# A change to a kernel

A Trainium2 kernel in raw Bass. Each change is traced through the code before it is run; then its result is given, and at the end why.

## The inputs

From the reference program:

~~~python
kernel_name = 'mk_sandwich_d1_jaxref_r4_3f0395'
_drawn_inputs = setup_inputs
def setup_inputs(seed: int=0):
    np.random.seed(seed)
    _w = jnp.asarray
    def _L0_attn_setup():
        import jax, jax.numpy as jnp
        import numpy as np
        D_MODEL = 256
        N_HEADS = 16
        D_HEAD = D_MODEL // N_HEADS
        SCALE = 1.0 / np.sqrt(D_HEAD).astype(np.float32)
        def _feature_map(x):
            return jax.nn.elu(x) + 1.0
        key = jax.random.key(seed)
        ks = jax.random.split(key, 7)
        b, s = (4, 512)
        w = 1.0 / np.sqrt(D_MODEL).astype(np.float32)
        return {'x': jax.random.normal(ks[0], (b, s, D_MODEL), dtype=jnp.float32), 'Wq': jax.random.normal(ks[1], (D_MODEL, D_MODEL), dtype=jnp.float32) * w, 'Wk': jax.random.normal(ks[2], (D_MODEL, D_MODEL), dtype=jnp.float32) * w, 'Wv': jax.random.normal(ks[3], (D_MODEL, D_MODEL), dtype=jnp.float32) * w, 'Wo': jax.random.normal(ks[4], (D_MODEL, D_MODEL), dtype=jnp.float32) * w, 'Wg': jax.random.normal(ks[5], (N_HEADS, D_MODEL), dtype=jnp.float32) * w, 'bg': jax.random.normal(ks[6], (N_HEADS,), dtype=jnp.float32) * 0.02}
    _L0_attn_in = _L0_attn_setup()
    def _L0_ffn_setup():
        import jax, jax.numpy as jnp
        import numpy as np
        EXPERTS = 8
        TOP_K = 2
        def swiglu(x, w1, w2, w3):
            h = x @ w1
            return h * jax.nn.sigmoid(h) * (x @ w2) @ w3
        key = jax.random.key(seed)
        ks = jax.random.split(key, 9)
        B, S, D = (4, 512, 256)
        H = 2 * D
        s = 0.02
        x = jax.random.normal(ks[0], (B, S, D), dtype=jnp.float32)
        gate_w = jax.random.normal(ks[1], (D, EXPERTS), dtype=jnp.float32) * s
        ew1 = jax.random.normal(ks[2], (EXPERTS, D, H), dtype=jnp.float32) * s
        ew2 = jax.random.normal(ks[3], (EXPERTS, D, H), dtype=jnp.float32) * s
        ew3 = jax.random.normal(ks[4], (EXPERTS, H, D), dtype=jnp.float32) * s
        sw1 = jax.random.normal(ks[5], (D, H), dtype=jnp.float32) * s
        sw2 = jax.random.normal(ks[6], (D, H), dtype=jnp.float32) * s
        sw3 = jax.random.normal(ks[7], (H, D), dtype=jnp.float32) * s
        return {'x': x, 'gate_w': gate_w, 'ew1': ew1, 'ew2': ew2, 'ew3': ew3, 'sw1': sw1, 'sw2': sw2, 'sw3': sw3}
    _L0_ffn_in = _L0_ffn_setup()
    _d = {'L0_attn_x': _L0_attn_in['x'], 'L0_attn_Wq': _L0_attn_in['Wq'], 'L0_attn_Wk': _L0_attn_in['Wk'], 'L0_attn_Wv': _L0_attn_in['Wv'], 'L0_attn_Wo': _L0_attn_in['Wo'], 'L0_attn_Wg': _L0_attn_in['Wg'], 'L0_attn_bg': _L0_attn_in['bg'], 'L0_ffn_gate_w': _L0_ffn_in['gate_w'], 'L0_ffn_ew1': _L0_ffn_in['ew1'], 'L0_ffn_ew2': _L0_ffn_in['ew2'], 'L0_ffn_ew3': _L0_ffn_in['ew3'], 'L0_ffn_sw1': _L0_ffn_in['sw1'], 'L0_ffn_sw2': _L0_ffn_in['sw2'], 'L0_ffn_sw3': _L0_ffn_in['sw3']}
    _x0 = _d['L0_attn_x']
    _d['L0_attn_x'] = jax.random.normal(jax.random.fold_in(jax.random.key(seed), 1), (2, 2048, 256), dtype=_x0.dtype)
    del _x0
    return _d
def setup_inputs(seed=0):
    import zlib
    import numpy as np
    out = dict(_drawn_inputs(seed))
    spreads = {}
    factors = {'L0_attn_bg': 2.829}
    for name, (base, spread) in spreads.items():
        noise = np.random.default_rng([zlib.crc32(name.encode()), seed]).standard_normal(out[name].shape)
        drawn = base * np.exp(spread * noise) if base else spread * noise
        out[name] = jnp.asarray(drawn.astype(out[name].dtype))
    for name, factor in factors.items():
        out[name] = (out[name] * factor).astype(out[name].dtype)
    return out
~~~

## The kernel

This version passes the check below. Parts that the changes do not touch are left out, as marked.

~~~python
from contextlib import ExitStack
import concourse.bass as bass
from concourse import mybir
ALU = mybir.AluOpType
ACT = mybir.ActivationFunctionType
F32 = mybir.dt.float32
F16 = mybir.dt.float16
BF16 = mybir.dt.bfloat16
U32 = mybir.dt.uint32
I32 = mybir.dt.int32
AX_X = mybir.AxisListType.X
RMAX = bass.bass_isa.ReduceOp.max
EPS = 1e-5
class Step:
    def __init__(self, half, side, kind=None):
        self.half, self.side, self.kind = half, side, kind
# ... lines 17 to 23 left out
    def index(self):
        return self.half * 2 + self.side
    @property
    def fixed(self):
        return isinstance(self.half, int)
def due(eng, sem, per, step, k):
# ... lines 30 to 32 left out
    eng.wait_ge(sem, n)
def due_dma(eng, sems, step, n=1):
    if step.fixed and step.half < 0:
        return
    eng.wait_ge(sems[step.side], (step.half + 1) * (16 * n))
def sandwich_kernel(nc, x, Wq, Wk, Wv, Wo, Wg, bg, gate_w, ew1, ew2, ew3, sw1, sw2, sw3, out):
    P = 128
    B, SEQ, D = x.shape
# ... lines 41 to 43 left out
    KC = D // P
    GH = P // DH
    GR = HEADS // GH
    SETH = 4
    NS = B * HEADS // SETH
    C = SEQ // P
    TOK = B * SEQ
    E = gate_w.shape[1]
    TOPK = 2
    H = ew1.shape[2]
    HC = H // P
    NE = E + 1
    HEAD = 6
    MW = KC * H
    CAP = TOK + P
# ... lines 59 to 61 left out
    RT = TOPK * TOK // P + E
# ... lines 63 to 69 left out
    with ctx:
        def sem(name):
            return ctx.enter_context(nc.semaphore(name))
        def sb(name, shape, dt=F32):
            return ctx.enter_context(nc.sbuf_tensor(name, shape, dt))
        xs_d = nc.dram_tensor("xs_scratch", [ROWS, D], F32).ap()
        ys_d = nc.dram_tensor("ys_scratch", [RT * P, D], F32).ap()
        x1_d = nc.dram_tensor("x1_scratch", [TOK, D], F32).ap()
        bank = [ctx.enter_context(nc.psum_tensor(f"bank{n}", [P, 512], F32)) for n in range(8)]
        W = sb("W", [P, NE, 3, MW])
        W16 = W[:].rearrange("p e m n -> p (e m n)").bitcast(F16).rearrange(
            "p (e m s n) -> p e m s n", e=NE, m=3, s=2)
        ident = sb("ident", [P, P])
        half_neg = sb("half_neg", [P, 2])
        wts_all = sb("wts_all", [P, C, B, TOPK])
        pos_all = sb("pos_all", [P, C, B * TOPK], U32)
        wmax = sb("wmax", [P, 2, NE])
        w_scale = sb("w_scale", [P, 3, NE])
        tab = sb("tab", [1, 2, RT], I32)
        choice_all = sb("choice_all", [P, C, B * TOPK])
        place_all = sb("place_all", [P, C, B * TOPK])
        iota8 = sb("iota8", [P, E])
        capoff = sb("capoff", [P, E])
        rowid = sb("rowid", [P, 1])
        total = sb("total", [P, E])
        pad_row = sb("pad_row", [P, E], U32)
        zrow = sb("zrow", [P, D])
# ... lines 97 to 102 stand in the diff
        dve_chain = sem("dve_chain")
        phase_a = ExitStack()
        def sa(name, shape, dt=F32):
            return phase_a.enter_context(nc.sbuf_tensor(name, shape, dt))
        late = W[:, HEAD:NE].rearrange("p e m n -> p (e m n)")
        taken = [0]
        def in_late(*shape):
# ... lines 110 to 113 left out
            assert taken[0] <= (NE - HEAD) * 3 * MW
# ... lines 115 to 121 left out
        wT = sa("wT", [P, 5, KC, D])
        gw = sa("gw", [P, KC, E])
# ... lines 124 to 132 left out
        x_in = [sa(f"x_in{n}", [P, B, D]) for n in range(2)]
        x_res = [sa(f"x_res{n}", [P, B, D]) for n in range(2)]
        st1 = sa("st1", [P, B, 6])
        mv1 = [sa(f"mv1_{n}", [P, B, 2]) for n in range(2)]
# ... lines 137 to 145 stand in the diff
        gT = sa("gT", [P, GR, B, P])
        ghi = sa("ghi", [P, GR, B, P], BF16)
        gt1 = sa("gt1", [P, GR, B, P])
        gr1 = sa("gr1", [P, GR, B, P])
        gparts = [sa(f"gparts{n}", [P, GR, B, P], BF16) for n in range(2)]
# ... lines 151 to 159 stand in the diff
        um = sa("um", [P, B, GR, P])
        state = sa("state", [P, B, GR, P])
        yT = [sa(f"yT{n}", [P, B, GR, P]) for n in range(2)]
        sto = sa("sto", [P, B, 6])
# ... lines 164 to 171 left out
        xn2T = sa("xn2T", [P, KC, B * P])
        lg = sa("lg", [P, B, E])
# ... lines 174 to 179 left out
        oh = sa("oh", [P, B, TOPK, E])
        chosen = sa("chosen", [P, B, E])
        csum = sa("csum", [P, E])
        slot = sa("slot", [P, B, E])
        posf = sa("posf", [P, B * TOPK])
        posi = [sa(f"posi{n}", [P, B * TOPK], U32) for n in range(2)]
        pA, pG, pY, pU, X0, X1 = bank[0:2], bank[2:4], bank[4], bank[5], bank[6], bank[7]
        names = ("wraw_loaded wT_done wT_ready xn_stats rstd1_ready xn_ready xT_done xnT_ready q_done rq_ready"
                 " eq_ready qT_ready k_done rk_ready ek_ready kT_ready g_done eg_ready g1_ready gT_ready ghi_ready"
                 " gpool gparts_ready gam_ready qg_ready qbd_ready v_done v_ready ktok_done gbc_done decay_ready"
# ... lines 190 to 192 left out
        S = {n: sem(n) for n in names}
        CONSTANTS = 24
        x_loaded = [sem(f"x_loaded{n}") for n in range(2)]
        xr_loaded = [sem(f"xr_loaded{n}") for n in range(2)]
        x1_stored = [sem(f"x1_stored{n}") for n in range(2)]
        xs_stored = [sem(f"xs_stored{n}") for n in range(2)]
        scattered = [sem(f"scattered{n}") for n in range(2)]
        s_total = sem("s_total")
        s_totals = sem("s_totals")
        s_pad = sem("s_pad_rows")
        s_padded = sem("s_padded")
        s_wmax = sem("s_wmax")
# ... lines 205 to 210 stand in the diff
        def settle(eng):
            eng.nop(nofuse=True)
        def free2(ap):
            return ap.rearrange("p a b -> p (a b)")
        def free3(ap):
            return ap.rearrange("p a b c -> p (a b c)")
        FIRST, LAST = -1, C
        LOOP = (3, C - 1)
        def run_bodies(eng, body):
            for i in range(FIRST, LOOP[0]):
                body(Step.of(i))
            with eng.Fori(LOOP[0] // 2, LOOP[1] // 2) as j:
                body(Step(j, 1))
                body(Step(j + 1, 0))
            for i in range(LOOP[1], LAST + 1):
                body(Step.of(i))
        def has(step):
            return not step.fixed or 0 <= step.index < C
        def sync_a(sp):
# ... lines 230 to 238 left out
            def body(i):
                a1, a3 = i + 1, i + -1
                if has(a1):
                    due(sp, S["xn_ready"], B, a1 + -2, B)
                    sp.dma_start(x_in[a1.side][:, :, :], x_by_step[a1.index]).then_inc(x_loaded[a1.side], 16)
                if has(a3):
                    due(sp, S["x1_ready"], 1, a3 + -2, 1)
                    sp.dma_start(x_res[a3.side][:, :, :], x_by_step[a3.index]).then_inc(xr_loaded[a3.side], 16)
                    due(sp, S["x1_ready"], 1, a3, 1)
                    sp.dma_start(x1_by_step[a3.index], x1[a3.side][:, :, :]).then_inc(x1_stored[a3.side], 16)
                    due(sp, S["xn2_ready"], B, a3, B)
                    sp.dma_start(xs_by_step[a3.index], xn2[a3.side][:, :, :]).then_inc(xs_stored[a3.side], 16)
            run_bodies(sp, body)
        def load_experts(act, first, end):
            for e in range(first, end):
                src = (ew1[e - 1], ew2[e - 1], ew3[e - 1]) if e else (sw1, sw2, sw3)
                for m in range(3):
                    act.dma_start(W[:, e, m, :].rearrange("p (c n) -> p c n", c=KC if m < 2 else HC),
                                  src[m].rearrange("(c p) n -> p c n", p=P)).then_inc(s_w[int(e >= HEAD)], 16)
        def scalar_a(act):
# ... lines 259 to 272 left out
            def body(i):
                a1, a2, a3 = i + 1, i, i + -1
                if has(a1):
                    due(act, S["xT_done"], 1, a1, 1)
                    due(act, S["v_done"], 1, a1 + -2, 1)
                    act.activation(free2(xnT[a1.side][:, :, :]), X1[:, :], ACT.Copy).then_inc(S["xnT_ready"], 1)
# ... lines 279 to 285 left out
                if has(a3):
                    due(act, S["xn2T_done"], 1, a3, 1)
                    due(act, S["gate_done"], 1, a3 + -1, 1)
                    act.activation(free2(xn2T[:, :, :]), X1[:, :], ACT.Copy).then_inc(S["xn2T_ready"], 1)
                if has(a1):
                    due(act, S["v_done"], 1, a1, 1)
                    due(act, S["U_done"], 1, a1 + -2, 1)
                    for b in range(B):
                        act.activation(vp[a1.side][:, b, :, DH:2 * DH],
                                       X0[:, b * D:(b + 1) * D].rearrange("p (h j) -> p h j", j=DH), ACT.Copy)\
# ... lines 296 to 298 left out
                    act.activation(free3(ghi[:, :, :, :]), free3(gT[:, :, :, :]), ACT.Copy)\
                       .then_inc(S["ghi_ready"], 1)
                if has(a3):
                    due(act, S["top_ready"], 1, a3, 1)
                    due(act, S["wts_ready"], 1, a3 + -1, 1)
                    act.activation(ew[:, :], dv[:, :], ACT.Exp).then_inc(S["ew_ready"], 1)
                if has(a2):
# ... lines 306 to 311 stand in the diff
            load_experts(act, HEAD, NE)
        def pool_a(pool):
            made = [0]
            def link(ins):
                made[0] += 1
                ins.then_inc(s_init, 1)
                pool.wait_ge(s_init, made[0])
# ... lines 319 to 329 left out
            link(pool.affine_select(out=sel[:, :, :], in_=sel[:, :, :], compare_op=ALU.is_ge, fill=0.0,
                                    base=0, pattern=[[-DH, GH], [0, P]], channel_multiplier=1))
            link(pool.affine_select(out=sel[:, :, :], in_=sel[:, :, :], compare_op=ALU.is_ge, fill=0.0,
# ... lines 333 to 349 left out
            def rstd(dst, mv, col, per, i, stats, ready, used):
                due(pool, S[stats], B, i, B)
                settle(pool)
                pool.tensor_scalar(ve[:, col, :], mv[:, :, 1], EPS, None, ALU.add).then_inc(S["pool_chain"], 1)
# ... lines 354 to 364 left out
            def body(i):
# ... lines 366 to 375 left out
                if has(a3):
                    due(pool, S["o_stats"], B, a3, B)
                    settle(pool)
                    pool.tensor_scalar(ve[:, 1, :], mvo[:, :, 1], EPS, None, ALU.add).then_inc(S["rstdo_ready"], 1)
# ... lines 380 to 387 left out
                    pool.tensor_tensor(free2(x1[a3.side][:, :, :]), free2(ln_o[:, :, :]),
                                       free2(x_res[a3.side][:, :, :]), ALU.add).then_inc(S["x1_ready"], 1)
                    due(pool, S["x1_stats"], B, a3, B)
                    settle(pool)
                    pool.tensor_scalar(ve[:, 2, :], mv2[:, :, 1], EPS, None, ALU.add).then_inc(S["rstd2_ready"], 1)
# ... lines 393 to 396 left out
                if has(a1):
# ... lines 398 to 400 left out
                    pool.tensor_scalar(free3(gt1[:, :, :, :]), free3(ghi[:, :, :, :]), part_mask[:, 0:1], None,
                                       ALU.mult).then_inc(S["gpool"], 1)
                    due(pool, S["gpool"], 4, a1, 1)
                    pool.tensor_tensor(free3(gr1[:, :, :, :]), free3(gT[:, :, :, :]), free3(gt1[:, :, :, :]),
                                       ALU.subtract).then_inc(S["gpool"], 1)
# ... lines 406 to 413 left out
                    pool.tensor_scalar(gt1[:, :, :, 1:P].rearrange("p g b t -> p (g b) t"),
                                       gp[:, :, :, 1:P].rearrange("p g b t -> p (g b) t"), part_mask[:, 1:2], None,
                                       ALU.mult).then_inc(S["gpool"], 1)
                    due(pool, S["gpool"], 4, a1, 4)
                    pool.tensor_tensor(gp[:, :, :, 1:P].rearrange("p g b t -> p (g b) t"),
                                       gr1[:, :, :, 1:P].rearrange("p g b t -> p (g b) t"),
                                       gt1[:, :, :, 1:P].rearrange("p g b t -> p (g b) t"), ALU.subtract)\
# ... lines 421 to 423 left out
                    pool.tensor_tensor(free3(qg[a1.side][:, :, :, :]), free3(qT[a1.side][:, :, :, :]),
                                       free3(gam[a1.side][:, :, :, :]), ALU.mult).then_inc(S["qg_ready"], 1)
                    block_diagonal(a1, 1)
                if has(a3):
                    due(pool, S["pos_ready"], 1, a3, 1)
                    due(pool, S["xn2_ready"], B, a3, B)
                    for b in range(B):
                        for k in range(TOPK):
                            settle(pool)
                            pool.indirect_dma_start(
# ... lines 434 to 440 stand in the diff
            pool.wait_ge(s_pad, 1)
            for e in range(E):
                settle(pool)
                pool.indirect_dma_start(xs_d[:, :], bass.IndirectOffsetOnAxis(ap=pad_row[:, e:e + 1], axis=0),
                                        zrow[:, :], None).then_inc(s_padded, 16)
        def tensor_a(pe):
# ... lines 447 to 449 left out
            for n in range(5):
                for k in range(KC):
# ... lines 452 to 457 left out
            def project(i, n, dst, done):
                for g in range(GR):
                    for k in range(KC):
                        last = mm(dst[:, g * B * P:(g + 1) * B * P], wT[:, n, k, g * P:(g + 1) * P],
                                  xnT[i.side][:, k, :], start=(k == 0), stop=(k == KC - 1))
# ... lines 463 to 499 left out
            def body(i):
# ... lines 501 to 563 left out
                if A1:
# ... lines 565 to 569 left out
                    last.then_inc(S["v_done"], 1)
# ... lines 571 to 605 left out
            pe.wait_ge(S["csum_ready"], 2 * C)
            pe.wait_ge(S["pos_ready"], C)
            mm(X1[:, 0:E], ones[:, :], csum[:, :], start=True, stop=True).then_inc(s_total, 1)
        def largest(first, end):
            late_ = int(first > 0)
            nc.vector.wait_ge(s_w[late_], 16 * 3 * (end - first))
            nc.vector.tensor_reduce(wmax[:, 0, first:end], W[:, first:end].rearrange("p e m n -> p e (m n)"), AX_X,
                                    ALU.max, apply_absolute_value=True).then_inc(s_wmax, 1)
        def scales(link, dve, first, end):
            V = nc.vector
            dve.wait_ge(s_wall, 1 + int(first > 0))
            at = slice(first, end)
            link(V.tensor_scalar(wmax[:, 0, at], wmax[:, 1, at], 1e-30, None, ALU.max))
            link(V.tensor_scalar(wmax[:, 1, at].bitcast(I32), wmax[:, 0, at].bitcast(I32), 0x7F800000, None,
                                 ALU.bitwise_and))
            link(V.tensor_scalar(w_scale[:, 0, at], wmax[:, 1, at], 4.0, None, ALU.mult))
            link(V.reciprocal(w_scale[:, 1, at], w_scale[:, 0, at]))
            link(V.tensor_tensor(w_scale[:, 2, at], w_scale[:, 0, at], w_scale[:, 0, at], ALU.mult))
            V.tensor_tensor(w_scale[:, 2, at], w_scale[:, 2, at], w_scale[:, 0, at], ALU.mult).then_inc(s_scale, 1)
        def vector_a(dve):
# ... lines 626 to 633 left out
            V.tensor_reduce(part_mask[:, :], tmp8[:, :, :], AX_X, ALU.add).then_inc(s_vinit, 1)
            dve.wait_ge(S["wraw_loaded"], 16 * (5 + 2 * GR))
            V.tensor_scalar(nbg[:, :], nbg[:, :], -1.0, None, ALU.mult).then_inc(s_vinit, 1)
# ... lines 637 to 639 left out
            chains = {n: sem(f"dve_{n}_chain") for n in ("s1", "so", "s2", "S", "top", "wt", "pos")}
# ... lines 641 to 651 left out
            def scan(i, s):
                due(dve, S["gbc_done"], NS, i, s + 1)
                due(dve, S["kd_ready"], NS, i, s - 1)
                V.tensor_tensor_scan(free2(decay[s % 2][:, :, :]), pG[s % 2][:, :], free2(diag4[:, :, :]), 0.0,
                                     ALU.mult, ALU.add).then_inc(S["decay_ready"], 1)
            def weigh(i, s):
# ... lines 658 to 661 left out
                V.tensor_tensor(free2(probs[s % 2][:, :, :]), pA[s % 2][:, :], free2(decay[s % 2][:, :, :]), ALU.mult)\
# ... lines 663 to 666 left out
                hs = slice(q * SETH * DH, (q + 1) * SETH * DH)
                V.tensor_tensor(kd[:, b, g, hs].rearrange("p (h d) -> p h d", d=DH),
                                pU[:, (b * GR + g) * P:(b * GR + g + 1) * P][:, hs].rearrange("p (h d) -> p h d", d=DH),
                                decay[s % 2][:, :, P - 1:P].broadcast_to([P, SETH, DH]), ALU.mult)\
                 .then_inc(S["kd_ready"], 1)
            def feature(i, src, ready, e_ready, dst, e):
                due(dve, S[e_ready], 1, i, 1)
                V.scalar_tensor_tensor(free3(dst[i.side][:, :, :, :]), src[:, :], 1.0, e[:, :], ALU.add, ALU.max)\
                 .then_inc(S[ready], 1)
            def body(i):
                a1, a2, a3 = i + 1, i, i + -1
                A1, A2, A3 = has(a1), has(a2), has(a3)
                if A3:
                    due(dve, S["o_done"], 1, a3, 1)
                    due(dve, S["rstdo_ready"], 2, a3 + -1, 1)
                    due(dve, S["ln_ready"], B, a3 + -1, B)
                    stat(a3, "so", [X0[:, b * D:(b + 1) * D] for b in range(B)], sto, mvo, "o_stats")
                if A1:
                    due_dma(dve, x_loaded, a1)
# ... lines 686 to 747 left out
                if A1:
                    due(dve, S["qg_ready"], 1, a1 + -2, 1)
                    for g in range(GR):
                        for b in range(B):
                            V.tensor_tensor_scan(gam[a1.side][:, g, b, :], gT[:, g, b, :], zeros[:, :], 1.0,
                                                 ALU.mult, ALU.add).then_inc(S["gam_ready"], 1)
                if A3:
                    due(dve, S["gate_done"], 1, a3, 1)
                    t = chains["top"]
                    V.tensor_copy(free2(lg[:, :, :]), X1[:, 0:B * E]).then_inc(t, 1)
# ... lines 758 to 766 left out
                    V.tensor_tensor(dv[:, :], mx[:, :, 1], mx[:, :, 0], ALU.subtract).then_inc(S["top_ready"], 1)
# ... lines 768 to 784 left out
                if A3:
                    c = chains["wt"]
                    due(dve, S["ew_ready"], 1, a3, 1)
                    V.tensor_scalar(wtmp[:, 0, :], ew[:, :], 1.0, None, ALU.add).then_inc(c, 1)
# ... lines 789 to 791 left out
                    V.tensor_copy(wts_all[:, bass.ds(a3.index, 1), :, 0], wtmp[:, 1, :].unsqueeze(1)).then_inc(c, 1)
                    V.tensor_tensor(wts_all[:, bass.ds(a3.index, 1), :, 1], wtmp[:, 1, :].unsqueeze(1),
                                    ew[:, :].unsqueeze(1), ALU.mult).then_inc(S["wts_ready"], 1)
                if A2:
                    weigh(a2, 7)
                if A3:
# ... lines 798 to 801 left out
                    V.tensor_tensor(slot[:, :, :], X1[:, B * E:2 * B * E].rearrange("p (b e) -> p b e", e=E),
                                    capoff[:, :].unsqueeze(1).broadcast_to([P, B, E]), ALU.add).then_inc(c, 1)
                    V.tensor_tensor(csum[:, :], csum[:, :], chosen[:, 0, :], ALU.add).then_inc(S["csum_ready"], 1)
                    due(dve, S["csum_ready"], 2, a3, 1)
                    V.tensor_tensor(csum[:, :], csum[:, :], chosen[:, 1, :], ALU.add).then_inc(S["csum_ready"], 1)
                    due(dve, c, N, a3, 1)
                    for b in range(B):
                        for k in range(TOPK):
                            V.tensor_tensor_reduce(out=oh[:, b, k, :], in0=oh[:, b, k, :], in1=slot[:, b, :],
                                                   scale=1.0, scalar=0.0, op0=ALU.mult, op1=ALU.add,
                                                   accum_out=posf[:, b * TOPK + k:b * TOPK + k + 1]).then_inc(c, 1)
                    due(dve, c, N, a3, 1 + B * TOPK)
                    due_dma(dve, scattered, a3 + -2, B * TOPK)
                    V.tensor_copy(place_all[:, bass.ds(a3.index, 1), :], posf[:, :].unsqueeze(1)).then_inc(c, 1)
                    V.tensor_copy(choice_all[:, bass.ds(a3.index, 1), :].rearrange("p c (b k) -> p (c b) k", b=B),
                                  mif[:, :, 0:TOPK]).then_inc(c, 1)
                    V.tensor_copy(posi[a3.side][:, :], posf[:, :]).then_inc(S["pos_ready"], 1)
                if A2:
# ... lines 820 to 822 left out
                    V.tensor_tensor(um[:, :, :, :].rearrange("p b g (h d) -> p (b g) h d", d=DH),
                                    pU[:, :].rearrange("p (a h d) -> p a h d", a=B * GR, d=DH),
                                    hmask[:, :].unsqueeze(1).unsqueeze(3).broadcast_to([P, B * GR, GH, DH]), ALU.mult)\
                     .then_inc(S["um_ready"], 1)
                    due(dve, S["um_ready"], 1, a2, 1)
                    due(dve, S["gam_ready"], GR * B, a2, GR * B)
                    for b in range(B):
                        for g in range(GR):
# ... lines 831 to 885 stand in the diff
        xl = [sc(f"xl{n}", [P, KC, P], F16) for n in range(2)]
        sl = [sc(f"sl{n}", [P, H]) for n in range(2)]
        gg = [sc(f"gg{n}", [P, H]) for n in range(2)]
        gh = [sc(f"gh{n}", [P, HC, P], F16) for n in range(2)]
        gl = [sc(f"gl{n}", [P, HC, P], F16) for n in range(2)]
        yo = [sc(f"yo{n}", [P, D]) for n in range(2)]
        ysh = sc("ysh", [P, ST, D])
        gi = [sc(f"gi{n}", [P, B * TOPK], U32) for n in range(2)]
        ya = [[[sc(f"ya{n}_{b}{k}", [P, D]) for k in range(TOPK)] for b in range(B)] for n in range(2)]
        cmb = [sc(f"cmb{n}", [P, B, D]) for n in range(2)]
        lnc = [sc(f"lnc{n}", [P, B, D]) for n in range(2)]
        x1c = W[:, 1:NE].rearrange("p e m n -> p (e m n)")[:, 0:B * C * D].rearrange(
            "p (b c d) -> p b c d", b=B, c=C)
        stc = [sc(f"stc{n}", [P, B, 6]) for n in range(2)]
        mvc = [sc(f"mvc{n}", [P, B, 2]) for n in range(2)]
        vec = [sc(f"vec{n}", [P, B]) for n in range(2)]
# ... lines 902 to 908 stand in the diff
        yo_stored = [sem(f"yo_stored{n}") for n in range(2)]
        namesC = "gi_ready mix1 mix2 stat1 stats_ready vare vare2 rstd_ready shift_ready lnc_ready oc_ready".split()
        U = {n: sem("c_" + n) for n in namesC}
        x1_loaded = [sem(f"x1_loaded{n}") for n in range(2)]
        ya_loaded = [sem(f"ya_loaded{n}") for n in range(2)]
        out_stored = sem("out_stored")
        HOOK = (EARLY // 4, EARLY // 2 - 1)
        MIX0 = RT + C + 3
        ENDS = MIX0 + C + 4
        def run_tiles(eng, body, largest_late=None, scale_late=None):
            def turns(first, end, kind):
                with eng.Fori(first, end) as j:
                    body(Step(j, 0, kind))
                    body(Step(j, 1, kind))
            def peeled(first, end):
                for t in range(first, end):
                    body(Step.of(t))
# ... lines 926 to 950 left out
        def expert_of(eng, t):
            if not is_routed(t):
                return bass.ds(0, 1)
            if t.fixed and t.index == EARLY:
                eng.wait_ge(s_tab, 1)
            return bass.ds(entry(eng, 0, t, E), 1)
        def sync_b(sp):
            for n in range(2):
                sp.wait_ge(xs_stored[n], 16 * C // 2)
            def body(t):
                if is_tile(t + 2):
                    u = t + 2
                    if is_routed(u):
                        if u.fixed and u.index == EARLY:
                            for n in range(2):
                                sp.wait_ge(scattered[n], 16 * B * TOPK * C // 2)
                            sp.wait_ge(s_padded, 16 * E)
                            sp.wait_ge(s_tab, 1)
                        e, row = entry(sp, 0, u, E), entry(sp, 1, u, SHARED - P)
                        sp.wait_ge(T["experts_split"], e)
# ... lines 971 to 974 left out
                    sp.dma_start(xt[t.side][:, :], xs_d[bass.ds(row, P), :]).then_inc(xt_loaded[t.side], 16)
                u = t + -2
                if is_tile(u) and is_routed(u):
                    due(sp, T["yo_ready"], 1, u, 1)
                    sp.dma_start(ys_d[bass.ds((u.index - EARLY) * P, P), :], yo[u.side][:, :])\
                      .then_inc(yo_stored[u.side], 16)
                c = t + -(MIX0 + 1)
                if c.fixed and c.index == 0:
                    sp.wait_ge(T["yo_ready"], T0)
                    for n in range(2):
                        sp.wait_ge(x1_stored[n], 16 * C // 2)
                if is_step(c) or is_step(c + -2):
                    due(sp, U["oc_ready"], 1, c + -2, 1)
                if is_step(c):
                    sp.dma_start(x1c[:, :, bass.ds(c.index, 1), :].rearrange("p b c d -> p (b c) d"),
                                 x1_by_step[c.index]).then_inc(x1_loaded[c.side], 16)
                if is_step(c + -2):
                    u = c + -2
                    sp.dma_start(out.rearrange("b (c p) d -> c p b d", p=P)[u.index],
                                 x1c[:, :, bass.ds(u.index, 1), :].rearrange("p b c d -> p (b c) d"))\
                      .then_inc(out_stored, 16)
            run_tiles(sp, body)
# ... lines 997 to 1003 stand in the diff
                    last = nc.tensor.transpose(pT[:, k * P:(k + 1) * P], xt[t.side][:, k * P:(k + 1) * P], ident[:, :])
                last.then_inc(T["xtT_done"], 1)
            def turn_g(t):
                due(pe, T["gg_ready"], 1, t, 1)
# ... lines 1008 to 1010 left out
            def hidden(t, e, m, dst, done, between=None):
                n = 0
                for k in range(KC):
                    if k == 1 and between is not None:
                        between()
                    for a, s in ((xh, 0), (xh, 1), (xl, 0)):
                        last = mm(dst[t.side][:, :], a[t.side][:, k, :],
                                  W16[:, e, m, s, k * H:(k + 1) * H], start=(n == 0), stop=(n == 3 * KC - 1))
# ... lines 1019 to 1035 left out
            def body(t):
                if t.fixed and t.index > NT + 1:
# ... lines 1038 to 1042 left out
                if is_tile(t):
                    due(pe, T["xl_ready"], 1, t, 1)
                    hidden(t, e, 0, pH1, "h1_done", between=lambda: transposes(t))
                else:
                    transposes(t)
                if is_tile(t):
                    hidden(t, e, 1, pH2, "h2_done")
                if is_tile(t + -2):
# ... lines 1051 to 1059 stand in the diff
                    due(act, T["ggT_done"], 1, u, 1)
                    due(act, T["y_done"], 1, u + -2, 1)
                    act.activation(gh[u.side][:, :, :].rearrange("p c t -> p (c t)"), pGT[:, :], ACT.Copy)\
                       .then_inc(T["gh_ready"], 1)
                if is_tile(t + 1):
                    u = t + 1
                    due(act, T["xtT_done"], 1, u, 1)
                    due(act, T["h2_done"], 1, u + -2, 1)
                    act.activation(xh[u.side][:, :, :].rearrange("p k t -> p (k t)"), pT[:, 0:D], ACT.Copy)\
                       .then_inc(T["xh_ready"], 1)
                if is_tile(t):
                    e = expert_of(act, t)
                    due(act, T["h1_done"], 1, t, 1)
                    due(act, T["gg_ready"], 1, t + -2, 1)
                    act.activation(sl[t.side][:, :], pH1[t.side][:, :], ACT.Silu, scale=w_scale[:, 0, e])\
# ... lines 1075 to 1083 left out
                if is_tile(t + -2):
# ... lines 1085 to 1090 left out
                    else:
                        dst = ysh[:, bass.ds(chunk(u), 1), :].rearrange("p a d -> p (a d)")
                    act.activation(dst, pYB[u.side][:, 0:D], ACT.Copy, scale=w_scale[:, 2, e])\
                       .then_inc(T["yo_ready"], 1)
            act.wait_ge(s_scale, 1)
# ... lines 1096 to 1114 stand in the diff
                due(dve, U["lnc_ready"], B, c + -2, B)
                for b in range(B):
                    V.scalar_tensor_tensor(cmb[c.side][:, b, :], ya[c.side][b][0][:, :],
                                           wts_all[:, bass.ds(c.index, 1), b, 0],
                                           ysh[:, bass.ds(c.index + b * C, 1), :].rearrange("p c d -> p (c d)"),
                                           ALU.mult, ALU.add).then_inc(U["mix1"], 1)
                for b in range(B):
                    due(dve, U["mix1"], B, c, b + 1)
                    V.scalar_tensor_tensor(cmb[c.side][:, b, :], ya[c.side][b][1][:, :],
                                           wts_all[:, bass.ds(c.index, 1), b, 1],
                                           cmb[c.side][:, b, :], ALU.mult, ALU.add).then_inc(U["mix2"], 1)
# ... lines 1126 to 1134 left out
            def residual(c):
# ... lines 1136 to 1138 left out
                V.tensor_tensor(x_, lnc[c.side][:, :, :], x_, ALU.add).then_inc(U["oc_ready"], 1)
            def body(t):
                if is_tile(t + -1):
# ... lines 1142 to 1144 left out
                    V.tensor_tensor(gl[u.side][:, :, :].rearrange("p c t -> p (c t)"), pGT[:, :],
                                    gh[u.side][:, :, :].rearrange("p c t -> p (c t)"), ALU.subtract)\
                     .then_inc(T["gl_ready"], 1)
                if is_tile(t + 1):
                    u = t + 1
                    due(dve, T["xh_ready"], 1, u, 1)
                    due(dve, T["h2_done"], 1, u + -2, 1)
                    V.tensor_tensor(xl[u.side][:, :, :].rearrange("p k t -> p (k t)"), pT[:, 0:D],
                                    xh[u.side][:, :, :].rearrange("p k t -> p (k t)"), ALU.subtract)\
                     .then_inc(T["xl_ready"], 1)
# ... lines 1155 to 1157 left out
                if is_tile(t):
                    e = expert_of(dve, t)
                    due(dve, T["silu_ready"], 1, t, 1)
                    due(dve, T["h2_done"], 1, t, 1)
                    due(dve, T["ggT_done"], 1, t + -2, 1)
                    V.scalar_tensor_tensor(gg[t.side][:, :], sl[t.side][:, :], w_scale[:, 1, e], pH2[t.side][:, :],
# ... lines 1164 to 1169 stand in the diff
            def split(e):
                whole = W[:, e].rearrange("p m n -> p (m n)")
                if e > 1:
                    pool.wait_ge(T["experts_split"], e - 1)
                pool.tensor_tensor(wtmp_p[:, :, :].rearrange("p m n -> p (m n)"), whole,
                                   w_scale[:, 1, e:e + 1].broadcast_to([P, 3 * MW]), ALU.mult).then_inc(T["pool_split"], 1)
                pool.wait_ge(T["pool_split"], 2 * e - 1)
                settle(pool)
                pool.tensor_copy(W16[:, e, :, 0, :], wtmp_p[:, :, :]).then_inc(T["pool_split"], 1)
                pool.wait_ge(T["pool_split"], 2 * e)
                pool.tensor_tensor(W16[:, e, :, 1, :], wtmp_p[:, :, :], W16[:, e, :, 0, :], ALU.subtract)\
                    .then_inc(T["experts_split"], 1)
            pool.wait_ge(s_scale, 1)
            split(1)
            pool.wait_ge(s_wmax, 2)
            pool.partition_all_reduce(wmax[:, 1, HEAD:NE], wmax[:, 0, HEAD:NE], P, RMAX).then_inc(s_wall, 1)
            for e in range(2, HEAD):
                split(e)
            pool.wait_ge(s_scale, 2)
            for e in range(HEAD, NE):
                split(e)
# ... lines 1191 to 1196 stand in the diff
                settle(pool)
                pool.tensor_copy(gi[c.side][:, :].unsqueeze(1), pos_all[:, bass.ds(c.index, 1), :])\
                    .then_inc(U["gi_ready"], 1)
                due(pool, U["gi_ready"], 1, c, 1)
                for b in range(B):
                    for k in range(TOPK):
                        settle(pool)
                        pool.indirect_dma_start(ya[c.side][b][k][:, :], None, ys_d[:, :], bass.IndirectOffsetOnAxis(
                            ap=gi[c.side][:, b * TOPK + k:b * TOPK + k + 1], axis=0)).then_inc(ya_loaded[c.side], 16)
            def rstd(c):
                due(pool, U["stats_ready"], B, c, B)
                settle(pool)
                pool.tensor_scalar(vec[c.side][:, :], mvc[c.side][:, :, 1], EPS, None, ALU.add).then_inc(U["vare"], 1)
# ... lines 1210 to 1214 left out
                pool.tensor_tensor(vec[c.side][:, :], mvc[c.side][:, :, 0], rsc[c.side][:, :], ALU.mult)\
# ... lines 1216 to 1220 left out
            def body(c):
# ... lines 1222 to 1276 left out
~~~

## The check

Each version is built for the chip and then run in the instruction-level simulator with its race detector on. The run must end, and the outputs must be finite and agree with the reference within bounds. A version can fail by a data race, a semaphore race, a deadlock, NaN or inf, wrong values, a read of memory that it has not written, or a refusal by the build. The simulator fills memory that was never written with NaN and refuses most reads of bytes that still belong to an earlier tile.

## Change 1, to the kernel above

~~~diff
--- before.py
+++ after.py
@@ -97,6 +97,10 @@
         tile_f = sb("tile_f", [1, RT])
         te = sb("te", [P, 5, E])
         te_i = sb("te_i", [P, E], I32)
+        tb = sb("tb", [1, 8, RT])
+        tg = sb("tg", [1, 2, RT, E])
+        found = sb("found", [P, C * B * TOPK, E])
+        wpart = sb("wpart", [P, HEAD, 3])
         s_w = [sem(f"s_w_loaded{n}") for n in range(2)]
         s_init = sem("s_init")
         s_vinit = sem("s_vinit")
@@ -137,9 +141,12 @@
         ve = sa("ve", [P, 3, B])
         rs1 = [sa(f"rs1_{n}", [P, B]) for n in range(2)]
         xn = sa("xn", [P, B, D])
-        xnT = [sa(f"xnT{n}", [P, KC, B * P]) for n in range(2)]
+        xnT_ = sa("xnT", [P, 2, KC, B * P])
+        xnT = [xnT_[:, n] for n in range(2)]
         rneg = sa("rneg", [P, GR * B * P])
-        ef = [sa(f"ef{n}", [P, GR * B * P]) for n in range(2)]
+        ef_ = sa("ef", [P, 2, GR * B * P])
+        ef = [ef_[:, n] for n in range(2)]
+        wtmp_b = [ef_[:, :, :].rearrange("p n t -> p (n t)"), xnT_[:, :, :, :].rearrange("p n k t -> p (n k t)")]
         qT = [sa(f"qT{n}", [P, GR, B, P]) for n in range(2)]
         kT = [sa(f"kT{n}", [P, GR, B, P]) for n in range(2)]
         eg = sa("eg", [P, GR, B, P])
@@ -151,9 +158,6 @@
         gam = [in_late(GR, B, P) for n in range(2)]
         qg = [in_late(GR, B, P) for n in range(2)]
         vp = [in_late(B, HEADS, VW) for n in range(2)]
-        tb = sa("tb", [1, 8, RT])
-        tg = sa("tg", [1, 2, RT, E])
-        found = sa("found", [P, C * B * TOPK, E])
         decay = [sa(f"decay{n}", [P, SETH, P]) for n in range(2)]
         probs = [sa(f"probs{n}", [P, SETH, P]) for n in range(2)]
         kd = sa("kd", [P, B, GR, P])
@@ -205,6 +209,9 @@
         s_wall = sem("s_wmax_all")
         s_scale = sem("s_scale")
         s_tab = sem("s_table")
+        s_wpart = sem("s_wmax_parts")
+        s_place = sem("s_place")
+        w_scaled, w_high, w_low = sem("w_scaled"), sem("w_high"), sem("w_low")
         x_by_step = x.rearrange("b (c p) d -> c p b d", p=P)
         x1_by_step = x1_d.rearrange("(b c p) d -> c p b d", b=B, p=P)
         xs_by_step = xs_d[SHARED:SHARED + TOK, :].rearrange("(b c p) d -> c p b d", b=B, p=P)
@@ -306,6 +313,10 @@
                     due(act, S["PV_done"], NS, a2, NS)
                     due(act, S["o_done"], 1, a2 + -2, 1)
                     act.activation(free3(yT[a2.side][:, :, :, :]), pY[:, :], ACT.Copy).then_inc(S["yT_ready"], 1)
+                if a2.fixed and a2.index == C - 1:
+                    for m in range(3):
+                        act.wait_ge(w_scaled, m + 1)
+                        act.activation(W16[:, 0, m, 0, :], wtmp_b[m % 2], ACT.Copy).then_inc(w_high, 1)
             run_bodies(act, body)
             act.wait_ge(S["U_done"], C)
             act.wait_ge(S["state_ready"], C * GR * B)
@@ -434,7 +445,7 @@
                                 xs_d[:, :], bass.IndirectOffsetOnAxis(
                                     ap=posi[a3.side][:, b * TOPK + k:b * TOPK + k + 1], axis=0),
                                 xn2[a3.side][:, b, :], None).then_inc(scattered[a3.side], 16)
-                if a3.fixed and a3.index == 1:
+                if i.fixed and i.index == C - 1:
                     pool.wait_ge(s_wmax, 1)
                     pool.partition_all_reduce(wmax[:, 1, 0:HEAD], wmax[:, 0, 0:HEAD], P, RMAX).then_inc(s_wall, 1)
             run_bodies(pool, body)
@@ -831,55 +842,55 @@
                             V.scalar_tensor_tensor(state[:, b, g, :], state[:, b, g, :],
                                                    gam[a2.side][:, g, b, P - 1:P], um[:, b, g, :],
                                                    ALU.mult, ALU.add).then_inc(S["state_ready"], 1)
-                if a3.fixed and a3.index == 1:
-                    largest(0, HEAD)
-            run_bodies(dve, body)
+                if a2.fixed and a2.index == C - 1:
+                    split_shared()
+                if not i.fixed:
+                    at = slice(0, 2) if i.side else slice(2, 3)
+                    e = bass.ds(i.half - (LOOP[0] + 1 - i.side) // 2, 1)
+                    V.tensor_reduce(wpart[:, e, at], W[:, e, at, :], AX_X, ALU.max, apply_absolute_value=True)\
+                     .then_inc(s_wpart, 1)
+                if i.fixed and i.index == LOOP[0] - 1:
+                    dve.wait_ge(s_w[0], 16 * 3 * HEAD)
+                if i.fixed and i.index == LOOP[1]:
+                    largest_of_parts()
             n = [0]
             def link(ins):
                 n[0] += 1
                 ins.then_inc(dve_chain, 1)
                 dve.wait_ge(dve_chain, n[0])
+            def largest_of_parts():
+                dve.wait_ge(s_wpart, 2 * HEAD)
+                V.tensor_reduce(wmax[:, 0, 0:HEAD], wpart[:, :, :], AX_X, ALU.max).then_inc(s_wmax, 1)
+            def split_shared():
+                scales(link, dve, 0, HEAD)
+                dve.wait_ge(s_scale, 1)
+                dve.wait_ge(S["v_done"], C)
+                dve.wait_ge(S["kT_ready"], C)
+                def scaled(m):
+                    if m >= 2:
+                        dve.wait_ge(w_low, m - 1)
+                    V.tensor_scalar(wtmp_b[m % 2], W[:, 0, m, :], w_scale[:, 1, 0:1], None, ALU.mult)\
+                     .then_inc(w_scaled, 1)
+                def low(m):
+                    dve.wait_ge(w_high, m + 1)
+                    V.tensor_tensor(W16[:, 0, m, 1, :], wtmp_b[m % 2], W16[:, 0, m, 0, :], ALU.subtract)\
+                     .then_inc(w_low, 1)
+                scaled(0)
+                scaled(1)
+                low(0)
+                scaled(2)
+                low(1)
+                low(2)
+            run_bodies(dve, body)
             dve.wait_ge(s_total, 1)
             link(V.tensor_copy(total[:, :], X1[:, 0:E]))
             link(V.tensor_tensor(slot[:, 0, :], total[:, :], capoff[:, :], ALU.add))
             link(V.tensor_scalar(slot[:, 1, :], slot[:, 0, :], rowid[:, :], None, ALU.add))
             V.tensor_copy(pad_row[:, :], slot[:, 1, :]).then_inc(s_pad, 1)
-            scales(link, dve, 0, HEAD)
-            link(V.tensor_scalar(te[:, 0, :], total[:, :], (P - 1) / 2.0, 1.0 / P, ALU.add, ALU.mult))
-            link(V.tensor_copy(te_i[:, :], te[:, 0, :]))
-            link(V.tensor_copy(te[:, 1, :], te_i[:, :]))
-            link(V.memset(te[:, 2, :], 0.0))
-            link(V.tensor_tensor_scan(te[:, 3, :], te[:, 1, :], te[:, 2, :], 0.0, ALU.add, ALU.add))
-            link(V.tensor_tensor(te[:, 0, :], te[:, 3, :], te[:, 1, :], ALU.subtract))
-            link(V.scalar_tensor_tensor(te[:, 4, :], te[:, 0, :], float(P), capoff[:, :], ALU.mult, ALU.subtract))
-            n_all = C * B * TOPK
-            link(V.tensor_tensor(found[:, :, :], choice_all[:, :, :].rearrange("p c n -> p (c n)").unsqueeze(2)
-                                 .broadcast_to([P, n_all, E]),
-                                 iota8[:, :].unsqueeze(1).broadcast_to([P, n_all, E]), ALU.is_equal))
-            link(V.tensor_tensor(found[:, :, :], found[:, :, :],
-                                 te[:, 4, :].unsqueeze(1).broadcast_to([P, n_all, E]), ALU.mult))
-            link(V.tensor_reduce(choice_all[:, :, :].rearrange("p c n -> p (c n)"), found[:, :, :], AX_X, ALU.add))
-            link(V.tensor_tensor(place_all[:, :, :], place_all[:, :, :], choice_all[:, :, :], ALU.add))
-            link(V.tensor_copy(pos_all[:, :, :], place_all[:, :, :]))
-            end, tiles = te[0:1, 3, :], te[0:1, 1, :]
-            link(V.tensor_tensor(tg[:, 0], tile_f[:, :].unsqueeze(2).broadcast_to([1, RT, E]),
-                                 end.unsqueeze(1).broadcast_to([1, RT, E]), ALU.is_ge))
-            link(V.tensor_reduce(tb[:, 0, :], tg[:, 0], AX_X, ALU.add))
-            link(V.tensor_tensor(tg[:, 1], tg[:, 0], tiles.unsqueeze(1).broadcast_to([1, RT, E]), ALU.mult))
-            link(V.tensor_reduce(tb[:, 1, :], tg[:, 1], AX_X, ALU.add))
-            link(V.tensor_tensor(tb[:, 2, :], tile_f[:, :], tb[:, 1, :], ALU.subtract))
-            link(V.tensor_scalar(tb[:, 3, :], tb[:, 0, :], float(CAP), None, ALU.mult))
-            link(V.scalar_tensor_tensor(tb[:, 4, :], tb[:, 2, :], float(P), tb[:, 3, :], ALU.mult, ALU.add))
-            link(V.tensor_scalar(tb[:, 5, :], tb[:, 0, :], float(E), None, ALU.is_lt))
-            link(V.tensor_tensor(tb[:, 6, :], tb[:, 4, :], tb[:, 5, :], ALU.mult))
-            link(V.tensor_scalar(tb[:, 0, :], tb[:, 0, :], float(E - 1), 1.0, ALU.min, ALU.add))
-            link(V.tensor_copy(tab[:, 0, :], tb[:, 0, :]))
-            V.tensor_copy(tab[:, 1, :], tb[:, 6, :]).then_inc(s_tab, 1)
         phase_a.close()
         phase_b = ExitStack()
         def sc(name, shape, dt=F32):
             return phase_b.enter_context(nc.sbuf_tensor(name, shape, dt))
-        wtmp_b = [sc(f"wtmp_b{n}", [P, MW]) for n in range(2)]
         wtmp_p = sc("wtmp_p", [P, 3, MW])
         xt = [sc(f"xt{n}", [P, D]) for n in range(2)]
         xh = [sc(f"xh{n}", [P, KC, P], F16) for n in range(2)]
@@ -902,7 +913,7 @@
         rsc = [sc(f"rsc{n}", [P, B]) for n in range(2)]
         shiftc = [sc(f"shiftc{n}", [P, B]) for n in range(2)]
         pT, pH1, pH2, pGT, pYB = bank[0], bank[1:3], bank[3:5], bank[5], bank[6:8]
-        namesB = ("late_chain pool_split experts_split w_scaled w_high w_low xtT_done xh_ready xl_ready h1_done h2_done"
+        namesB = ("late_chain pool_split experts_split xtT_done xh_ready xl_ready h1_done h2_done"
                   " silu_ready gg_ready ggT_done gh_ready gl_ready y_done yo_ready").split()
         T = {n: sem("b_" + n) for n in namesB}
         xt_loaded = [sem(f"xt_loaded{n}") for n in range(2)]
@@ -997,7 +1008,7 @@
             sp.wait_ge(out_stored, 16 * C)
         def tensor_b(pe):
             mm = nc.tensor.matmul
-            pe.wait_ge(T["w_low"], 3)
+            pe.wait_ge(w_low, 3)
             def turn_x(t):
                 due_dma(pe, xt_loaded, t)
                 for k in range(KC):
@@ -1051,9 +1062,6 @@
                     project(t + -2, e_before)
             run_tiles(pe, body)
         def scalar_b(act):
-            for m in range(3):
-                act.wait_ge(T["w_scaled"], m + 1)
-                act.activation(W16[:, 0, m, 0, :], wtmp_b[m % 2][:, :], ACT.Copy).then_inc(T["w_high"], 1)
             def body(t):
                 if is_tile(t + -1):
                     u = t + -1
@@ -1096,19 +1104,46 @@
             run_tiles(act, body)
         def vector_b(dve):
             V = nc.vector
-            dve.wait_ge(s_scale, 1)
-            for m in range(3):
-                V.tensor_scalar(wtmp_b[m % 2][:, :], W[:, 0, m, :], w_scale[:, 1, 0:1], None, ALU.mult)\
-                 .then_inc(T["w_scaled"], 1)
-                dve.wait_ge(T["w_high"], m + 1)
-                dve.wait_ge(T["w_scaled"], m + 1)
-                V.tensor_tensor(W16[:, 0, m, 1, :], wtmp_b[m % 2][:, :], W16[:, 0, m, 0, :], ALU.subtract)\
-                 .then_inc(T["w_low"], 1)
             n = [0]
             def link(ins):
                 n[0] += 1
                 ins.then_inc(T["late_chain"], 1)
                 dve.wait_ge(T["late_chain"], n[0])
+            def tiles_of_experts():
+                link(V.tensor_scalar(te[:, 0, :], total[:, :], (P - 1) / 2.0, 1.0 / P, ALU.add, ALU.mult))
+                link(V.tensor_copy(te_i[:, :], te[:, 0, :]))
+                link(V.tensor_copy(te[:, 1, :], te_i[:, :]))
+                link(V.memset(te[:, 2, :], 0.0))
+                link(V.tensor_tensor_scan(te[:, 3, :], te[:, 1, :], te[:, 2, :], 0.0, ALU.add, ALU.add))
+                link(V.tensor_tensor(te[:, 0, :], te[:, 3, :], te[:, 1, :], ALU.subtract))
+                link(V.scalar_tensor_tensor(te[:, 4, :], te[:, 0, :], float(P), capoff[:, :], ALU.mult, ALU.subtract))
+            def expert_of_tiles():
+                end, tiles = te[0:1, 3, :], te[0:1, 1, :]
+                link(V.tensor_tensor(tg[:, 0], tile_f[:, :].unsqueeze(2).broadcast_to([1, RT, E]),
+                                     end.unsqueeze(1).broadcast_to([1, RT, E]), ALU.is_ge))
+                link(V.tensor_reduce(tb[:, 0, :], tg[:, 0], AX_X, ALU.add))
+                link(V.tensor_tensor(tg[:, 1], tg[:, 0], tiles.unsqueeze(1).broadcast_to([1, RT, E]), ALU.mult))
+                link(V.tensor_reduce(tb[:, 1, :], tg[:, 1], AX_X, ALU.add))
+            def rows_of_tiles():
+                link(V.tensor_tensor(tb[:, 2, :], tile_f[:, :], tb[:, 1, :], ALU.subtract))
+                link(V.tensor_scalar(tb[:, 3, :], tb[:, 0, :], float(CAP), None, ALU.mult))
+                link(V.scalar_tensor_tensor(tb[:, 4, :], tb[:, 2, :], float(P), tb[:, 3, :], ALU.mult, ALU.add))
+                link(V.tensor_scalar(tb[:, 5, :], tb[:, 0, :], float(E), None, ALU.is_lt))
+                link(V.tensor_tensor(tb[:, 6, :], tb[:, 4, :], tb[:, 5, :], ALU.mult))
+                link(V.tensor_scalar(tb[:, 0, :], tb[:, 0, :], float(E - 1), 1.0, ALU.min, ALU.add))
+                link(V.tensor_copy(tab[:, 0, :], tb[:, 0, :]))
+                V.tensor_copy(tab[:, 1, :], tb[:, 6, :]).then_inc(s_tab, 1)
+            def rows_of_choices():
+                n_all = C * B * TOPK
+                link(V.tensor_tensor(found[:, :, :], choice_all[:, :, :].rearrange("p c n -> p (c n)").unsqueeze(2)
+                                     .broadcast_to([P, n_all, E]),
+                                     iota8[:, :].unsqueeze(1).broadcast_to([P, n_all, E]), ALU.is_equal))
+                link(V.tensor_tensor(found[:, :, :], found[:, :, :],
+                                     te[:, 4, :].unsqueeze(1).broadcast_to([P, n_all, E]), ALU.mult))
+                link(V.tensor_reduce(choice_all[:, :, :].rearrange("p c n -> p (c n)"), found[:, :, :], AX_X, ALU.add))
+                link(V.tensor_tensor(place_all[:, :, :], place_all[:, :, :], choice_all[:, :, :], ALU.add))
+                V.tensor_copy(pos_all[:, :, :], place_all[:, :, :]).then_inc(s_place, 1)
+            table = {0: tiles_of_experts, 1: expert_of_tiles, 2: rows_of_tiles, 3: rows_of_choices}
             def mix(c):
                 due_dma(dve, ya_loaded, c, B * TOPK)
                 due(dve, T["yo_ready"], 1, c + (RT + C), 1)
@@ -1164,6 +1199,8 @@
                                            ALU.mult, ALU.mult).then_inc(T["gg_ready"], 1)
                 if is_step(c):
                     mix(c)
+                if t.fixed and t.index in table:
+                    table[t.index]()
             run_tiles(dve, body, largest_late=lambda: largest(HEAD, NE),
                       scale_late=lambda: scales(link, dve, HEAD, NE))
         def pool_b(pool):
@@ -1191,6 +1228,7 @@
         def pool_c(pool):
             for n in range(2):
                 pool.wait_ge(yo_stored[n], 16 * RT // 2)
+            pool.wait_ge(s_place, 1)
             def gather(c):
                 due_dma(pool, ya_loaded, c + -2, B * TOPK)
                 due(pool, U["mix2"], B, c + -2, B)
~~~

### Trace

1. The diff, hunk by hunk.
 - Persistent SBUF: `tb`, `tg` and `found` move from phase A to `sb`. `wpart [P, HEAD, 3]` is new.
 - `xnT` and `ef` become halves of the single tensors `xnT_` and `ef_`. `wtmp_b` becomes flat views of `ef_` and `xnT_`.
 - New semaphores are `s_wpart` and `s_place`. `w_scaled`, `w_high` and `w_low` leave `T`.
 - ScalarE body: at `a2.index == C - 1`, three copies into `W16[:, 0, m, 0, :]`.
 - Pool body: the `partition_all_reduce` of `wmax` 0:HEAD moves from `a3.index == 1` to `i.index == C - 1`.
 - VectorE body: `largest(0, HEAD)` goes. `split_shared()`, partial reduces into `wpart`, a wait on `s_w[0]` and `largest_of_parts()` arrive. `scales` and the table code leave the tail.
 - Phase B: the sbuf `wtmp_b` goes, TensorE waits `w_low`, the shared split goes from `scalar_b` and `vector_b`, and the table code becomes functions called from tiles 0 to 3.
 - `pool_c` waits `s_place`.

2. Constants. `x` is (2, 2048, 256), so B = 2, C = 16, KC = 2, GR = 2, H = 512, MW = 1024, E = 8, RT = 2*4096/128 + 8 = 72, NS = 8. `LOOP = (3, C - 1)` = (3, 15), `FIRST, LAST = -1, C`. Bodies run fixed for -1, 0, 1, 2, then `Fori(1, 7)` gives six trips, then fixed for 15 and 16.

3. Shapes of the new views. `ef_` holds 2*GR*B*P = 2*512 = 1024 per partition, and `xnT_` holds 2*2*256 = 1024. Both equal MW. `xnT[n] = xnT_[:, n]` is [P, 2, 256], as `xnT[i.side][:, k, :]` and `free2(...)` expect. `ef[n]` is [P, 512]. These close.

4. Do the partial reduces cover every expert? Side 1 has `half` = j and (4 - 1)//2 = 1, so e = j - 1. Side 0 has `half` = j + 1 and 4//2 = 2, so e = j - 1 again. For j = 1: e = 0, matrices 0 and 1, then matrix 2. For j = 4: e = 3. For j = 6: e = 5. All 6 by 3 cells of `wpart` are written, with 12 increments of `s_wpart`, equal to `2 * HEAD`. The output is [P, 1, 2] or [P, 1, 1] and the input has one more axis, reduced over X. The operands are fp32 in SBUF, legal for VectorE.

5. Are the weights loaded before those reads? `if i.fixed and i.index == LOOP[0] - 1: dve.wait_ge(s_w[0], 16 * 3 * HEAD)` stands at the end of body 2, just before the loop. The value 288 is 6*3 DMAs at 16 each, the full count that the Trainium skill (DMA page) requires. The head loads themselves are in left-out lines of `scalar_a`; the former `largest(0, HEAD)` waited for the same value at the same body.

6. The chain for the scale, walked from its consumer. `split_shared()` starts with `scales(link, dve, 0, HEAD)`, whose first instruction is `dve.wait_ge(s_wall, 1 + int(first > 0))`, so `s_wall >= 1`.
 - The first increment of `s_wall` is on Pool, `if i.fixed and i.index == C - 1: pool.wait_ge(s_wmax, 1)` and then `partition_all_reduce(...).then_inc(s_wall, 1)`.
 - The first increment of `s_wmax` is in `largest_of_parts()`: `V.tensor_reduce(wmax[:, 0, 0:HEAD], wpart[:, :, :], ...).then_inc(s_wmax, 1)`, on VectorE.

7. Question: in which body and position does VectorE issue each? `a1, a2, a3 = i + 1, i, i + -1`, so `a2` is `i`. `if a2.fixed and a2.index == C - 1: split_shared()` fires at body 15. `if i.fixed and i.index == LOOP[1]: largest_of_parts()` has LOOP[1] = C - 1 = 15, so it fires at body 15 also. Inside that body the text order is `split_shared()`, the non-fixed reduces (skipped), the LOOP[0] - 1 wait (skipped), `largest_of_parts()`. Both functions are defined below `body` and merely called from it, so call order is emission order.

8. VectorE at body 15 therefore waits `s_wall >= 1` before it has issued the reduce that raises `s_wmax`. Pool at its body 15 waits `s_wmax >= 1` before the reduce that raises `s_wall`. Values at that point are `s_wpart` = 12, `s_wmax` = 0 and `s_wall` = 0.

9. Could another increment break the cycle? `s_wmax` is otherwise raised in `largest`, whose remaining printed use is `largest_late=lambda: largest(HEAD, NE)` within `run_tiles(dve, ...)`, in `vector_b`, later on the same VectorE queue. `s_wall` has its other increment in `pool_b` after `pool.wait_ge(s_wmax, 2)`. Neither is reachable. VectorE is in order and a wait blocks what follows it, so nothing can overtake. The cycle depends on no timing.

10. Does anything else fail earlier? ScalarE at body 15 waits `w_scaled >= 1`, which comes after the stuck wait, so it also stops. Until body 15 the only new memory accesses are the `wpart` writes, to disjoint cells, and reads of `W[:, 0:HEAD]`. `late = W[:, HEAD:NE]` keeps the phase A aliases outside that range. Nothing printed writes the head weights during the loop after the loads.

11. The split itself, if it were reached. `scaled(0)` and `scaled(1)` follow `v_done >= 16` and `kT_ready >= 16`, closing the last projection reads of `xnT_` and the last key-side reads of `ef_`. ScalarE copies m after `w_scaled >= m + 1`. `low(m)` waits `w_high >= m + 1`, which implies the scaled tile has landed. `scaled(2)` waits `w_low >= 1` before overwriting `wtmp_b[0]`, and `w_high >= 1` was seen in `low(0)`. W16's high half of matrix m overlays raw bytes of matrix m only, read by `scaled(m)` beforehand. This part is consistent.

12. Space. Phase A gains `wpart`, 72 bytes. Phase B gains `found` 2048, `tb` 2304, `tg` 4608 and 72, less 2*4096 for `wtmp_b`, a net of 840 bytes. The total cannot be formed from the printed lines and the growth is small.

13. Phase B tables. `table` runs in order at tiles 0 to 3. `s_tab` is raised at tile 2, while its waits stand at the first routed tile, `EARLY`, whose value is left out. `s_place` is raised at tile 3 and awaited in `pool_c`. `total` is written before either. Nothing in the printed lines contradicts this order, and the run does not get there.

14. Weighing. The cycle of steps 6 to 9 is certain on every schedule: VectorE waits for `s_wall`, Pool for `s_wmax`, and the instructions that could raise `s_wmax` stand behind VectorE's wait. No race or illegal operand was found ahead of it. The forecast is a deadlock at step 15 of phase A.

Verdict before the run: it deadlocks (chance of passing: 3 in 100).

### Result

The version deadlocked.

~~~text
DeadlockException: Deadlock detected!
simulate(): machine quiescent with 17 timeline(s) still parked — deadlock:
  core 0 I-161: parked on SemWait { wait: SyncWait { sync_type: semaphore, id: 148, ant_name: Some("x1_ready"), wait_mode: sem_ge_imm, wait_value: Some(16), wait_reg: None }, receive_overhead_ns: 0 }
  core 0 I-2361: parked on SemWait { wait: SyncWait { sync_type: semaphore, id: 177, ant_name: Some("s_wmax"), wait_mode: sem_ge_imm, wait_value: Some(1), wait_reg: None }, receive_overhead_ns: 35 }
  core 0 I-4041: parked on SemWait { wait: SyncWait { sync_type: semaphore, id: 178, ant_name: Some("s_wmax_all"), wait_mode: sem_ge_imm, wait_value: Some(1), wait_reg: None }, receive_overhead_ns: 7 }
  core 0 I-6474: parked on SemWait { wait: SyncWait { sync_type: semaphore, id: 151, ant_name: Some("xn2_ready"), wait_mode: sem_ge_imm, wait_value: Some(32), wait_reg: None }, receive_overhead_ns: 12 }
[cut]
~~~

## Trying a fix

Steps 7 and 8 found this fault. I-4041, parked on `s_wmax_all` at 1, matches VectorE's wait in `scales`; I-2361, parked on `s_wmax` at 1, matches Pool's wait. The repair must issue `largest_of_parts()` ahead of `split_shared()` in VectorE's body 15.

~~~diff
--- before.py
+++ after.py
@@ -844,4 +844,5 @@
                                                    ALU.mult, ALU.add).then_inc(S["state_ready"], 1)
                 if a2.fixed and a2.index == C - 1:
+                    largest_of_parts()
                     split_shared()
                 if not i.fixed:
@@ -852,6 +853,4 @@
                 if i.fixed and i.index == LOOP[0] - 1:
                     dve.wait_ge(s_w[0], 16 * 3 * HEAD)
-                if i.fixed and i.index == LOOP[1]:
-                    largest_of_parts()
             n = [0]
             def link(ins):
~~~

VectorE now raises `s_wmax` before it waits for `s_wall`. Pool's body 15 needs only VectorE work issued earlier in that body, so `s_wall` follows, then the split with ScalarE. `s_wpart` already reaches 12 in the loop, and no semaphore count or space total changes. The remaining risk lies behind the old deadlock: left-out lines decide whether tiles 0 to 3 are fixed and how the phase A memory under `wtmp_b` is handed over. That risk looks moderate. Chance of passing: 85 in 100.

The patched version passed the check.

The run confirms the order `largest_of_parts()`, then `split_shared()`, in the simulator; the patched version was not run on a chip. It cures the fault and undoes no part of the change. Any earlier point of that body would also do for `largest_of_parts()`. In the forecast, "needs only VectorE work issued earlier in that body" is too narrow, since earlier bodies count, and it guessed at left-out Pool lines.

## Why change 1 failed

A wait blocks what follows on its engine, so the instruction that starts a chain through another engine has to be issued before the wait for its answer. The code shows this. Before the change, `largest(0, HEAD)` stood in body 2 and `scales` after `run_bodies`. The Trainium skill's page on hangs names an unsatisfiable set of semaphore waits as a cause, so a chip would hang too (not run).

The trace in hindsight. The forecast of a deadlock was right, and for the real cause: steps 7 to 9 decided it and hold. The figures recount: six loop trips, 12 `s_wpart` increments, and 72 + 2048 + 2304 + 4608 - 8192 = 840 bytes. Step 5 rested on left-out head loads, step 11 on left-out lines for the last readers of `xnT_` and `ef_`, and step 13 on the unprinted value of `EARLY`. The patched version keeps those parts, so its pass supports them under the simulator only.

To carry over. When a reduction and its consumer stand on one in-order engine, in one body or in several, with a step on another engine between them, check that the call raising the first semaphore is emitted before the call waiting for the answer.
